# A change to a kernel

A Trainium2 kernel in raw Bass for eight cores. Each change is traced through the code before it is run; then its result is given, and at the end why.

## The reference

~~~python
import numpy as np
import jax
import jax.numpy as jnp
def _softmax(x, axis=-1):
    return jax.nn.softmax(x, axis=axis)
def _gelu(x):
    return jax.nn.gelu(x, approximate=True)
def _silu(x):
    return jax.nn.silu(x)
def _sigmoid(x):
    return jax.nn.sigmoid(x)
def _layernorm(x, axis=-1, eps=1e-5):
    m = jnp.mean(x, axis=axis, keepdims=True)
    v = jnp.var(x, axis=axis, keepdims=True)
    return (x - m) / jnp.sqrt(v + eps)
def _scatter_add(tgt, idx, src, axis=0):
    return tgt.at[idx].add(src)
def _segment_sum(src, seg, n):
    return jax.ops.segment_sum(src, seg, n)
kernel_name = 'mk_seq_preln_d1_jaxref_1024_ed0070'
def setup_inputs(seed: int = 0):
    np.random.seed(seed)
    _w = jnp.asarray
    def _L0_attn_setup():
        import jax, jax.numpy as jnp
        import numpy as np
        NUM_HEADS = 16
        USE_MASKING = True
        NEG_INF = -1000000000.0
        key = jax.random.key(seed)
        k1, k2 = jax.random.split(key)
        B, S, D = (2, 2048, 1024)
        x = jax.random.normal(k1, (B, S, D), dtype=jnp.float32)
        qkv_weights = jax.random.normal(k2, (D, 3 * D), dtype=jnp.float32) * (1.0 / np.sqrt(D))
        return {'x': x, 'qkv_weights': qkv_weights}
    _L0_attn_in = _L0_attn_setup()
    def _L0_ffn_setup():
        import jax, jax.numpy as jnp
        import numpy as np
        B, S, H = (2, 1024, 1024)
        DFF = 2048
        E = 8
        TOPK = 2
        def _expert_ffn(x, w1, b1, w2, b2, wg, bg, w3, b3):
            x1 = jnp.einsum('bsh,hf->bsf', x, w1) + b1
            x2 = jnp.einsum('bsh,hf->bsf', x, w2) + b2
            z = x1 * x2
            s = jax.nn.silu(jnp.einsum('bsf,fg->bsg', z, wg) + bg)
            return jnp.einsum('bsg,gh->bsh', s, w3) + b3
        key = jax.random.key(seed)
        ks = jax.random.split(key, 12)
        sc = 0.02
        return {'x': jax.random.normal(ks[0], (B, S, H), jnp.float32), 'gate_w': jax.random.normal(ks[1], (H, E), jnp.float32) * sc, 'gate_b': jnp.zeros((E,), jnp.float32), 'w1': jax.random.normal(ks[2], (E, H, DFF), jnp.float32) * sc, 'b1': jnp.zeros((E, DFF), jnp.float32), 'w2': jax.random.normal(ks[3], (E, H, DFF), jnp.float32) * sc, 'b2': jnp.zeros((E, DFF), jnp.float32), 'wg': jax.random.normal(ks[4], (E, DFF, DFF), jnp.float32) * sc, 'bg': jnp.zeros((E, DFF), jnp.float32), 'w3': jax.random.normal(ks[5], (E, DFF, H), jnp.float32) * sc, 'b3': jnp.zeros((E, H), jnp.float32)}
    _L0_ffn_in = _L0_ffn_setup()
    _d = {
        "L0_attn_x": _L0_attn_in["x"],
        "L0_attn_qkv_weights": _L0_attn_in["qkv_weights"],
        "L0_ffn_gate_w": _L0_ffn_in["gate_w"],
        "L0_ffn_gate_b": _L0_ffn_in["gate_b"],
        "L0_ffn_w1": _L0_ffn_in["w1"],
        "L0_ffn_b1": _L0_ffn_in["b1"],
        "L0_ffn_w2": _L0_ffn_in["w2"],
        "L0_ffn_b2": _L0_ffn_in["b2"],
        "L0_ffn_wg": _L0_ffn_in["wg"],
        "L0_ffn_bg": _L0_ffn_in["bg"],
        "L0_ffn_w3": _L0_ffn_in["w3"],
        "L0_ffn_b3": _L0_ffn_in["b3"],
    }
    _x0 = _d["L0_attn_x"]
    _d["L0_attn_x"] = jax.random.normal(jax.random.fold_in(jax.random.key(seed), 1), (4, 4096, 1024), dtype=_x0.dtype)
    del _x0
    return _d
def reference(L0_attn_x, L0_attn_qkv_weights, L0_ffn_gate_w, L0_ffn_gate_b, L0_ffn_w1, L0_ffn_b1, L0_ffn_w2, L0_ffn_b2, L0_ffn_wg, L0_ffn_bg, L0_ffn_w3, L0_ffn_b3):
    def _L0_attn_ref(x, qkv_weights):
        import jax, jax.numpy as jnp
        import numpy as np
        NUM_HEADS = 16
        USE_MASKING = True
        NEG_INF = -1000000000.0
        B, S, D = x.shape
        H = NUM_HEADS
        Dh = D // H
        qkv = jnp.einsum('bsd,de->bse', x, qkv_weights)
        qkv = qkv.reshape(-1, 3 * D)
        pre_q = qkv[:, 0 * D:1 * D].reshape(-1, S, H, Dh)
        pre_k = qkv[:, 1 * D:2 * D].reshape(-1, S, H, Dh)
        pre_v = qkv[:, 2 * D:3 * D].reshape(-1, S, H, Dh)
        q = jnp.transpose(pre_q, (0, 2, 1, 3)).reshape(-1, S, Dh)
        v = jnp.transpose(pre_v, (0, 2, 1, 3)).reshape(-1, S, Dh)
        k = jnp.transpose(pre_k, (0, 2, 3, 1)).reshape(-1, S, Dh)
        scale = jnp.asarray(np.sqrt(Dh), dtype=x.dtype)
        a = jnp.einsum('aib,ajb->aij', q, k) / scale
        if USE_MASKING:
            tril = jnp.tril(jnp.ones((S, S), dtype=x.dtype))[None]
            a = tril * a + NEG_INF * (1.0 - tril)
        a = jax.nn.softmax(a, axis=-1)
        heads = jnp.einsum('aij,ajb->aib', a, v)
        heads = heads.reshape(-1, H, S, Dh)
        heads = jnp.transpose(heads, (0, 2, 1, 3)).reshape(-1, S, D)
        return heads
    def _L0_ffn_ref(x, gate_w, gate_b, w1, b1, w2, b2, wg, bg, w3, b3):
        import jax, jax.numpy as jnp
        import numpy as np
        B, S, H = (2, 1024, 1024)
        DFF = 2048
        E = 8
        TOPK = 2
        def _expert_ffn(x, w1, b1, w2, b2, wg, bg, w3, b3):
            x1 = jnp.einsum('bsh,hf->bsf', x, w1) + b1
            x2 = jnp.einsum('bsh,hf->bsf', x, w2) + b2
            z = x1 * x2
            s = jax.nn.silu(jnp.einsum('bsf,fg->bsg', z, wg) + bg)
            return jnp.einsum('bsg,gh->bsh', s, w3) + b3
        logits = jnp.einsum('bsh,he->bse', x, gate_w) + gate_b
        topv, topi = jax.lax.top_k(logits, TOPK)
        probs = jax.nn.softmax(topv, axis=-1)
        out = jnp.zeros_like(x)
        for e in range(E):
            we = jnp.sum(probs * (topi == e), axis=-1)
            y = _expert_ffn(x, w1[e], b1[e], w2[e], b2[e], wg[e], bg[e], w3[e], b3[e])
            out = out + we[..., None] * y
        return out
    x = L0_attn_x
    x = x + _L0_attn_ref(_layernorm(x, axis=-1), L0_attn_qkv_weights)
    x = x + _L0_ffn_ref(_layernorm(x, axis=-1), L0_ffn_gate_w, L0_ffn_gate_b, L0_ffn_w1, L0_ffn_b1, L0_ffn_w2, L0_ffn_b2, L0_ffn_wg, L0_ffn_bg, L0_ffn_w3, L0_ffn_b3)
    return x
~~~

## The kernel

This version passes the check below. Parts that the changes do not touch are left out, as marked.

~~~python
import numpy as np
import ml_dtypes
import collections
from contextlib import ExitStack
import concourse.bass as bass
import concourse.mybir as mybir
from concourse.bass_utils import run_bass_kernel_spmd
F32 = mybir.dt.float32
BF16 = mybir.dt.bfloat16
I32 = mybir.dt.int32
AF = mybir.ActivationFunctionType
ALU = mybir.AluOpType
AX = mybir.AxisListType
B, S, D = 4, 4096, 1024
NH, DH = 16, 64
E, DFF = 8, 2048
NT = 16
NT_SEQ = 32
HC = 8
FC = DFF // 128
GC = DFF // 128
NEG = -1.0e9
NHP = NH // 2
NPB = 6
PLAG = 3
def attention_order():
    ev = []
    def put(time, kind, hp, a, h=0, b=0):
        ev.append((time, len(ev), kind, hp, a, h, b))
# ... lines 30 to 33 left out
    for hp in range(NHP):
# ... lines 35 to 65 left out
    for _, _, kind, hp, a, h, b in ev:
# ... lines 67 to 75 left out
ORDER = attention_order()
TAKEN = {"K": "a_k", "Q": "a_q", "V": "v_v", "M": "v_m", "T": "v_t", "S": "a_p", "X": "v_x"}
TB = 256
NTT = TB // 128
CAP = 2048 // TB
NBLK = 4096 // TB + E - 1
NCH = 20
CHUNK = 4096
CST = {}
_o = 0
for _n, _w in (("iota8", 8), ("kT", CAP), ("tri", 64), ("ib", NBLK), ("icp", NCH), ("pcol", 1)):
    CST[_n] = (_o, _o + _w)
    _o += _w
NCST = _o
SEMS = (
    "g_qkv", "g_gate", "g_ones", "g_vones", "q_const", "v_self",
    "v_var", "a_sd", "v_nb", "a_xn", "p_tr", "v_xT", "v_add", "a_sq",
    "p_k", "a_k0", "a_k", "p_q", "a_q", "p_v", "v_v", "p_m", "v_m", "v_nm", "p_t", "v_t",
    "p_s", "a_p", "p_pv", "a_oc", "p_x", "v_x",
    "q_x2d", "q_zero", "v_lg", "v_top", "a_sig", "v_oh", "p_rank", "v_idx",
    "g_xd", "q_xr", "p_xt", "v_xT2", "p_g", "g_cast",
    "p_a2", "p_a", "a_x2", "v_z", "p_b", "a_s", "p_c", "v_y", "v_out", "q_out",
)
def build_program():
    nc = bass.Bass("TRN2", target_bir_lowering=False)
    din = {}
    din["x_seq"] = nc.dram_tensor("x_seq", [NT_SEQ, 128, D], F32, kind="ExternalInput").ap()
    din["wq"] = nc.dram_tensor("wq", [NHP * 128, 2 * D], F32, kind="ExternalInput").ap()
    din["wk"] = nc.dram_tensor("wk", [NHP // 2 * 128, 2 * D], F32, kind="ExternalInput").ap()
    din["wv"] = nc.dram_tensor("wv", [NHP // 2 * 128, 2 * D], F32, kind="ExternalInput").ap()
    din["gate_w"] = nc.dram_tensor("gate_w", [D, E], F32, kind="ExternalInput").ap()
    din["gate_b"] = nc.dram_tensor("gate_b", [1, E], F32, kind="ExternalInput").ap()
    din["wtab"] = nc.dram_tensor("wtab", [E * NCH * 128, CHUNK], F32, kind="ExternalInput").ap()
    din["btab"] = nc.dram_tensor("btab", [E * 128, 48], F32, kind="ExternalInput").ap()
    din["b3"] = nc.dram_tensor("b3", [E, D], F32, kind="ExternalInput").ap()
    din["cst"] = nc.dram_tensor("cst", [128, NCST], F32, kind="ExternalInput").ap()
    din["cbf"] = nc.dram_tensor("cbf", [128, 7 * 128], BF16, kind="ExternalInput").ap()
    din["ident_f"] = nc.dram_tensor("ident_f", [128, 128], F32, kind="ExternalInput").ap()
    out_hbm = nc.dram_tensor("out", [NT, 128, D], F32, kind="ExternalOutput").ap()
    scr = {}
    scr["wq"] = nc.dram_tensor("scr_wq", [NHP * 128, 2 * D], BF16, kind="Internal").ap()
    scr["wk"] = nc.dram_tensor("scr_wk", [NHP // 2 * 128, 2 * D], BF16, kind="Internal").ap()
    scr["wv"] = nc.dram_tensor("scr_wv", [NHP // 2 * 128, 2 * D], BF16, kind="Internal").ap()
    scr["att"] = nc.dram_tensor("scr_att", [NT, 128, D], F32, kind="Internal").ap()
    scr["w"] = nc.dram_tensor("scr_w", [E * NCH * 128, CHUNK], BF16, kind="Internal").ap()
    scr["b3"] = nc.dram_tensor("scr_b3", [E, D], BF16, kind="Internal").ap()
    scr["x2"] = nc.dram_tensor("scr_x2", [NT, 128, D], F32, kind="Internal").ap()
    scr["xd"] = nc.dram_tensor("scr_xd", [NBLK * TB, D], BF16, kind="Internal").ap()
    scr["y"] = nc.dram_tensor("scr_y", [NBLK * TB, D], F32, kind="Internal").ap()
    with ExitStack() as ctx:
        sb = lambda n, s_, dt: ctx.enter_context(nc.sbuf_tensor(n, s_, dt))
        sm = {n: ctx.enter_context(nc.semaphore(n)) for n in SEMS}
        xst_sem = [ctx.enter_context(nc.semaphore(f"q_xst{j}")) for j in range(8)]
        wq_sem, wk_sem, wv_sem = (ctx.enter_context(nc.semaphore(f"q_w{j}")) for j in "qkv")
        att_sem = [ctx.enter_context(nc.semaphore(f"q_att{j}")) for j in range(2)]
        xo_sem = [ctx.enter_context(nc.semaphore(f"q_xo{j}")) for j in range(NT)]
        w_sem = [ctx.enter_context(nc.semaphore(f"g_w{c}")) for c in range(NCH)]
        b_sem = [ctx.enter_context(nc.semaphore(f"g_b{j}")) for j in range(2)]
        b3_sem = [ctx.enter_context(nc.semaphore(f"g_b3{j}")) for j in range(2)]
        y_sem = [ctx.enter_context(nc.semaphore(f"q_y{j}")) for j in range(2 * NTT)]
        x2l_sem = [ctx.enter_context(nc.semaphore(f"q_x2l{j}")) for j in range(4)]
        ga_sem = [ctx.enter_context(nc.semaphore(f"g_ga{j}")) for j in range(4)]
        gb_sem = [ctx.enter_context(nc.semaphore(f"g_gb{j}")) for j in range(4)]
        st_sem = [ctx.enter_context(nc.semaphore(f"q_st{j}")) for j in range(4)]
# ... lines 140 to 152 left out
        idx3 = sb("idx3", [128, NBLK], I32)
        actx = ctx.enter_context(ExitStack())
        asb = lambda n, s_, dt: actx.enter_context(nc.sbuf_tensor(n, s_, dt))
        aps = lambda n, s_, dt: actx.enter_context(nc.psum_tensor(n, s_, dt))
        xn1T = asb("xn1T", [128, HC * S], BF16)
        xn1T_v = xn1T[:, :].rearrange("p (c t) -> p c t", c=HC)
        vS = [asb(f"vS{j}", [128, NT_SEQ * 192], BF16) for j in range(3)]
        wq_sl = asb("wq_sl", [128, 2 * D], BF16)
        wk_sl = asb("wk_sl", [128, 2 * D], BF16)
        wv_sl = asb("wv_sl", [128, 2 * D], BF16)
        zero_sb = asb("zero_sb", [128, D], BF16)
        with ExitStack() as lctx:
            lsb = lambda n, s_, dt: lctx.enter_context(nc.sbuf_tensor(n, s_, dt))
            xst = [lsb(f"xst{j}", [128, D], F32) for j in range(8)]
            xnb = [lsb(f"xnb{j}", [128, D], BF16) for j in range(6)]
            bns = lsb("bns", [128, 48], F32)
            mv = [lsb(f"mv{j}", [128, 8], F32) for j in range(2)]
            sd1 = [lsb(f"sd1{j}", [128, 12], F32) for j in range(2)]
            psTR = [lctx.enter_context(nc.psum_tensor(f"psTR{j}", [128, 1024], BF16)) for j in range(4)]
        ident_f = asb("identf_sb", [128, 128], F32)
        kT = [asb(f"kT{j}", [128, S], BF16) for j in range(4)]
        qT = [asb(f"qT{j}", [128, 2 * NT * 128], BF16) for j in range(2)]
        nM = [asb(f"nM{j}", [128, 1024], BF16) for j in range(4)]
        pT = [asb(f"pT{j}", [128, 1024], BF16) for j in range(NPB)]
        ot = [asb(f"ot{j}", [128, 512], F32) for j in range(3)]
        att = [asb(f"att{j}", [128, 512], F32) for j in range(2)]
        nmc = [asb(f"nmc{j}", [128, 1024], BF16) for j in range(2)]
        pm = [asb(f"pm{j}", [128, 32], F32) for j in range(2)]
        nmx = asb("nmx", [128, 8], F32)
        rl = asb("rl", [128, 8], F32)
        ring = [aps(f"ring{j}", [128, 1024], F32) for j in range(3)]
        acc = aps("acc", [128, 1024], F32)
        actx.close()
        with ExitStack() as l2ctx:
            l2sb = lambda n, s_, dt: l2ctx.enter_context(nc.sbuf_tensor(n, s_, dt))
            l2ps = lambda n, s_, dt: l2ctx.enter_context(nc.psum_tensor(n, s_, dt))
# ... lines 189 to 212 left out
        fsb = lambda n, s_, dt: ctx.enter_context(nc.sbuf_tensor(n, s_, dt))
# ... lines 214 to 221 left out
        with ExitStack() as wctx:
            wbuf = [wctx.enter_context(nc.sbuf_tensor(f"wbuf{c}", [128, CHUNK], BF16)) for c in range(NCH)]
        psA1 = [ctx.enter_context(nc.psum_tensor(f"psA1{j}", [128, 512], F32)) for j in range(2)]
        psA2 = [ctx.enter_context(nc.psum_tensor(f"psA2{j}", [128, 512], F32)) for j in range(2)]
        psB = [ctx.enter_context(nc.psum_tensor(f"psB{j}", [128, 512], F32)) for j in range(2)]
        psC = [ctx.enter_context(nc.psum_tensor(f"psC{j}", [128, 512], F32)) for j in range(2)]
# ... lines 228 to 230 left out
        def cc(name):
            return cst[:, CST[name][0]:CST[name][1]]
        def te(buf):
            return buf[:, :].rearrange("p (t e) -> p t e", e=E)
        def per_tile(ap):
            return ap.rearrange("p (t o) -> p t o", o=1).broadcast_to([128, NT, E])
        def per_expert(ap, n):
            return ap.rearrange("p (o e) -> p o e", o=1).broadcast_to([128, n, E])
        def sync_program(q):
            q.dma_start(out=cbf[:, :], in_=din["cbf"]).then_inc(sm["q_const"], 16)
            q.dma_start(out=cst[:, :], in_=din["cst"]).then_inc(sm["q_const"], 16)
            for n in range(NT_SEQ):
                if n >= 8:
                    q.wait_ge(sm["a_xn"], n - 7)
                q.dma_start(out=xst[n % 8][:, :], in_=din["x_seq"][n]).then_inc(xst_sem[n % 8], 16)
            def load_q(hp):
                q.dma_start(out=wq_sl[:, :], in_=scr["wq"][hp * 128:(hp + 1) * 128, :]).then_inc(wq_sem, 16)
            def load_k(p2):
                q.dma_start(out=wk_sl[:, :], in_=scr["wk"][p2 * 128:(p2 + 1) * 128, :]).then_inc(wk_sem, 16)
            def load_v(p2):
                q.dma_start(out=wv_sl[:, :], in_=scr["wv"][p2 * 128:(p2 + 1) * 128, :]).then_inc(wv_sem, 16)
            def store_att(hp):
                for g in range(4):
                    n = hp * 4 + g
                    q.wait_ge(sm["v_x"], 2 * n + 2)
                    q.dma_start(out=scr["att"][4 * g:4 * g + 4, :, hp * 128:(hp + 1) * 128].rearrange("a p d -> p a d"),
                                in_=att[n % 2][:, :].rearrange("p (a d) -> p a d", a=4)).then_inc(att_sem[n % 2], 16)
            q.wait_ge(sm["g_qkv"], 48)
            load_k(0)
            load_q(0)
            load_v(0)
            q.wait_ge(sm["v_xT"], NT_SEQ)
            q.dma_start(out=ident_f[:, :], in_=din["ident_f"]).then_inc(sm["q_const"], 16)
            q.wait_ge(sm["g_ones"], 2)
            q.dma_start(out=scr["xd"].rearrange("(n p) d -> p n d", p=128),
                        in_=zero_sb[:, :].rearrange("p (o d) -> p o d", o=1).broadcast_to(
                            [128, NBLK * NTT, D])).then_inc(sm["q_zero"], 16)
            for hp in range(NHP):
                if hp % 2 == 0 and hp + 2 < NHP:
                    q.wait_ge(sm["p_k"], 16 * (hp // 2 + 1))
                    load_k(hp // 2 + 1)
                if hp + 1 < NHP:
                    q.wait_ge(sm["p_q"], 8 * (hp + 1))
                    load_q(hp + 1)
                if hp:
                    store_att(hp - 1)
                if hp % 2 and hp + 1 < NHP:
                    q.wait_ge(sm["p_v"], 16 * (hp // 2 + 1))
                    load_v(hp // 2 + 1)
            store_att(NHP - 1)
            for j in range(2):
                q.wait_ge(att_sem[j], 16 * NHP * 2)
            for i in range(NT):
                q.dma_start(out=x2[:, i * D:(i + 1) * D], in_=din["x_seq"][2 * i]).then_inc(xo_sem[i], 16)
                q.dma_start(out=atl[i][:, :], in_=scr["att"][i]).then_inc(xo_sem[i], 16)
            for i in range(NT):
                q.wait_ge(sm["v_add"], i + 1)
                q.dma_start(out=scr["x2"][i], in_=x2[:, i * D:(i + 1) * D]).then_inc(sm["q_x2d"], 16)
            q.wait_ge(sm["g_xd"], 32 * 16)
            q.wait_ge(sm["q_x2d"], 16 * NT)
            def load_rows(b):
                q.dma_start(out=xrow[:, :].rearrange("p (t d) -> p t d", t=NTT),
                            in_=scr["xd"][b * TB:(b + 1) * TB, :].rearrange("(t p) d -> p t d", p=128)
                            ).then_inc(sm["q_xr"], 16)
            load_rows(0)
            for b in range(NBLK):
                if b + 1 < NBLK:
                    q.wait_ge(sm["p_xt"], NTT * (b + 1))
                    load_rows(b + 1)
                for m in range(2 * NTT):
                    hh, tt = m // NTT, m % NTT
                    q.wait_ge(sm["v_y"], b * 2 * NTT + m + 1)
                    r = b * TB + tt * 128
                    q.dma_start(out=scr["y"][r:r + 128, hh * 512:(hh + 1) * 512],
                                in_=y_sb[:, tt * D + hh * 512:tt * D + (hh + 1) * 512]).then_inc(y_sem[m], 16)
            q.wait_ge(sm["p_c"], NBLK * 2 * NTT)
            for i in range(NT + 2):
                if i < NT:
                    j = i % 4
                    if i >= 4:
                        q.wait_ge(st_sem[j], 16 * (i // 4))
                    q.dma_start(out=xo[j][:, :], in_=scr["x2"][i]).then_inc(x2l_sem[j], 16)
                if i >= 2:
                    n = i - 2
                    q.wait_ge(sm["v_out"], n + 1)
                    q.dma_start(out=out_hbm[n], in_=xo[n % 4][:, :]).then_inc(st_sem[n % 4], 16)
            for j in range(4):
                q.wait_ge(st_sem[j], 16 * (NT // 4))
        def gpsimd_program(g):
            g.dma_start(out=scr["wk"], in_=din["wk"]).then_inc(sm["g_qkv"], 16)
            g.dma_start(out=scr["wq"], in_=din["wq"]).then_inc(sm["g_qkv"], 16)
            g.dma_start(out=scr["wv"], in_=din["wv"]).then_inc(sm["g_qkv"], 16)
            g.dma_start(out=gb_sb[:, :], in_=din["gate_b"]).then_inc(sm["g_gate"], 16)
            g.dma_start(out=gw_sb[:, :].rearrange("p (c e) -> p c e", c=HC),
                        in_=din["gate_w"].rearrange("(c p) e -> p c e", p=128)).then_inc(sm["g_gate"], 16)
            g.memset(ones_sb[:, :], 1.0).then_inc(sm["g_ones"], 1)
            g.memset(zero_sb[:, :], 0.0).then_inc(sm["g_ones"], 1)
            for j in range(3):
                g.memset(vS[j][:, :].rearrange("p (t f) -> p t f", f=192)[:, :, 64:128], 1.0).then_inc(sm["g_vones"], 1)
            g.wait_ge(sm["g_gate"], 32)
            g.wait_ge(sm["a_xn"], NT_SEQ)
            g.dma_start(out=scr["b3"], in_=din["b3"]).then_inc(sm["g_cast"], 16)
            rows = 4 * 128
            for n in range(E * NCH // 4):
                g.wait_ge(sm["g_cast"], 16 * (n + 1))
                g.dma_start(out=scr["w"][n * rows:(n + 1) * rows, :],
                            in_=din["wtab"][n * rows:(n + 1) * rows, :]).then_inc(sm["g_cast"], 16)
            g.wait_ge(sm["g_cast"], 16 * (E * NCH // 4 + 1))
            g.wait_ge(sm["q_zero"], 16)
            g.wait_ge(sm["a_xn"], NT_SEQ + NT)
            g.wait_ge(sm["v_idx"], 1)
            for i in range(NT):
                for dst in (dst1, dst2):
                    g.indirect_dma_start(out=scr["xd"], out_offset=bass.IndirectOffsetOnAxis(ap=dst[:, i:i + 1], axis=0),
                                         in_=xn2[:, i * D:(i + 1) * D], in_offset=None).then_inc(sm["g_xd"], 16)
            last_row = g.to_reg(E * NCH * 128 - 1)
            g.wait_ge(sm["g_xd"], 32 * 16)
            g.wait_ge(sm["q_x2d"], 16 * NT)
            for b in range(NBLK):
                j = b % 2
                if b >= 2:
                    g.wait_ge(sm["a_s"], GC * (b - 1))
                    g.wait_ge(sm["v_z"], FC * (b - 1))
                    g.wait_ge(sm["p_c"], 2 * NTT * (b - 1))
                g.indirect_dma_start(out=bias[j][:, :], out_offset=None, in_=din["btab"],
                                     in_offset=bass.IndirectOffsetOnAxis(ap=idxb[:, b:b + 1], axis=0)
                                     ).then_inc(b_sem[j], 16)
                g.indirect_dma_start(out=b3r[j][:, :], out_offset=None, in_=scr["b3"],
                                     in_offset=bass.IndirectOffsetOnAxis(ap=idx3[0:2, b:b + 1], axis=0)
                                     ).then_inc(b3_sem[j], 16)
                for c in range(NCH):
# ... lines 362 to 365 left out
                    elif b:
                        g.wait_ge(sm["p_c"], 2 * NTT * (b - 1) + NTT * ((c - 16) // 2 + 1))
                    g.indirect_dma_start(out=wbuf[c][:, :], out_offset=None, in_=scr["w"],
                                         in_offset=bass.IndirectOffsetOnAxis(
                                             ap=idxw[:, b * NCH + c:b * NCH + c + 1], axis=0),
                                         bounds_check=last_row, oob_is_err=False
                                         ).then_inc(w_sem[c], 16)
            g.wait_ge(sm["p_c"], NBLK * 2 * NTT)
            for m in range(2 * NTT):
                g.wait_ge(y_sem[m], 16 * NBLK)
# ... lines 376 to 385 left out
        def tensor_program(t):
            t.wait_ge(sm["q_const"], 32)
            for n in range(NT_SEQ):
                t.wait_ge(sm["a_xn"], n + 1)
                if n >= 4:
                    t.wait_ge(sm["v_xT"], n - 3)
# ... lines 392 to 394 left out
                ins.then_inc(sm["p_tr"], 1)
            t.wait_ge(sm["v_xT"], NT_SEQ)
            t.wait_ge(sm["g_vones"], 3)
            t.wait_ge(sm["q_const"], 48)
            count = collections.Counter()
            for kind, hp, a, h, b, slot, before in ORDER:
                if before:
                    t.wait_ge(sm[TAKEN[before[0]]], before[1])
                ps = ring[slot] if slot is not None else acc
                kb, qb, vb = kT[hp % 4], qT[hp % 2], vS[hp % 3]
                n4 = hp * 4 + a
                if kind == "K":
                    t.wait_ge(wk_sem, 16 * (hp // 2 + 1))
                    for k in range(2):
                        tok = (2 * a + k) * 128
                        for hc in range(HC):
                            ins = t.matmul(ps[:, k * 256:(k + 1) * 256], xn1T_v[:, hc, tok:tok + 128],
                                           wk_sl[:, hc * 256:(hc + 1) * 256], start=(hc == 0 and k == 0),
                                           stop=(hc == HC - 1 and k == 1))
                    ins.then_inc(sm["p_k"], 1)
                elif kind == "Q":
                    t.wait_ge(wq_sem, 16 * (hp + 1))
                    for hc in range(HC):
                        own = xn1T_v[:, hc, a * 1024:(a + 1) * 1024].rearrange("p (j o t) -> p j o t", o=2, t=128)
                        ins = t.matmul(ps[:, 0:512].rearrange("p (j t) -> p j t", t=128),
                                       wq_sl[:, hc * 256 + h * 128:hc * 256 + h * 128 + 128],
                                       own[:, :, 0, :], start=(hc == 0), stop=(hc == HC - 1))
                    ins.then_inc(sm["p_q"], 1)
                elif kind == "V":
                    t.wait_ge(wv_sem, 16 * (hp // 2 + 1))
                    for k in range(2):
                        for hc in range(HC):
                            tok = xn1T_v[:, hc, a * 256:(a + 1) * 256].rearrange("p (x r) -> p x r", r=2)
                            ins = t.matmul(ps[:, k * 256:(k + 1) * 256], tok[:, :, k],
                                           wv_sl[:, hc * 256:(hc + 1) * 256], start=(hc == 0 and k == 0),
                                           stop=(hc == HC - 1 and k == 1))
                    ins.then_inc(sm["p_v"], 1)
# ... lines 432 to 489 left out
                else:
# ... lines 491 to 495 left out
                    ins.then_inc(sm["p_x"], 1)
            t.wait_ge(sm["g_gate"], 32)
            t.wait_ge(sm["g_ones"], 1)
            for i in range(NT):
                sl, n = i % 2, NT_SEQ + i
                t.wait_ge(sm["a_xn"], n + 1)
                if i >= 2:
                    t.wait_ge(sm["v_xT"], n - 1)
# ... lines 504 to 508 left out
                if i >= 2:
                    t.wait_ge(sm["v_lg"], i - 1)
                for hc in range(HC):
                    t.matmul(psG[sl][:, 0:E], xn2T[sl][:, hc * 128:(hc + 1) * 128],
                             gw_sb[:, hc * 8:(hc + 1) * 8], start=(hc == 0), stop=False)
                t.matmul(psG[sl][:, 0:E], ones_sb[0:1, :], gb_sb[0:1, :],
                         start=False, stop=True).then_inc(sm["p_g"], 1)
            t.wait_ge(sm["v_oh"], 1)
            t.matmul(psR[:, 0:NT * E], tri_sb, ohs[:, :], start=True, stop=False)
            for i in range(NT - 1):
                t.matmul(psR[:, (i + 1) * E:NT * E].rearrange("p (t e) -> p t e", e=E), ones_sb[:, :],
                         per_expert(ohs[:, i * E:(i + 1) * E], NT - 1 - i), start=False, stop=(i == NT - 2))
            for i in range(NT):
                ins = t.matmul(psN[:, 0:E], ones_sb[:, :], ohs[:, i * E:(i + 1) * E],
                               start=(i == 0), stop=(i == NT - 1))
            ins.then_inc(sm["p_rank"], 1)
            def rows_back(b, tt):
                if tt == 0:
                    t.wait_ge(sm["q_xr"], 16 * (b + 1))
                if b >= 2:
                    t.wait_ge(sm["v_y"], (b - 1) * 2 * NTT)
                for hc in range(HC):
                    ins = t.transpose(psC[tt % 2][:, :].bitcast(BF16)[:, hc * 128:(hc + 1) * 128],
                                      xrow[:, tt * D + hc * 128: tt * D + (hc + 1) * 128], ident_bf)
                ins.then_inc(sm["p_xt"], 1)
            t.wait_ge(sm["v_idx"], 1)
            for tt in range(NTT):
                rows_back(0, tt)
            for b in range(NBLK):
                x = xT[b % 2]
                t.wait_ge(sm["v_xT2"], NTT * (b + 1))
                for f in range(FC):
                    j, m = f % 2, b * FC + f
# ... lines 542 to 546 left out
                    for ps, wb in ((psA2, wbuf[f // 4 * 2 + 1]), (psA1, wbuf[f // 4 * 2])):
                        for hc in range(HC):
                            o = hc * 512 + (f % 4) * 128
                            ins = t.matmul(ps[j][:, 0:TB], wb[:, o:o + 128], x[:, hc * TB:(hc + 1) * TB],
                                           start=(hc == 0), stop=(hc == HC - 1))
                        ins.then_inc(sm["p_a2" if ps is psA2 else "p_a"], 1)
                for gc in range(GC):
                    j, m = gc % 2, b * GC + gc
# ... lines 555 to 567 left out
                if b + 1 < NBLK:
                    t.wait_ge(sm["v_xT2"], NTT * (b + 2))
                t.wait_ge(b3_sem[b % 2], 16 * (b // 2 + 1))
                for m in range(2 * NTT):
# ... lines 572 to 586 left out
        def vector_program(v):
            own = [0]
            def step(ins):
                ins.then_inc(sm["v_self"], 1)
                own[0] += 1
            def settle():
                v.wait_ge(sm["v_self"], own[0])
            def stats(n4):
                for k in range(4):
# ... lines 596 to 606 left out
            def scales(n4):
                v.wait_ge(sm["a_sd"], n4 + 1)
                step(v.reciprocal(sd1[n4 % 2][:, 4:8], sd1[n4 % 2][:, 0:4]))
                settle()
                v.scalar_tensor_tensor(sd1[n4 % 2][:, 8:12],
                                       mv[n4 % 2][:, :].rearrange("p (k o) -> p k o", o=2)[:, :, 0], -1.0,
                                       sd1[n4 % 2][:, 4:8], ALU.mult, ALU.mult).then_inc(sm["v_nb"], 1)
            stats(0)
            for n4 in range(NT_SEQ // 4):
# ... lines 616 to 618 left out
                for n in range(n4 * 4, n4 * 4 + 4):
                    v.wait_ge(sm["p_tr"], n + 1)
                    v.tensor_copy(xn1T_v[:, :, n * 128:(n + 1) * 128],
                                  psTR[n % 4][:, :].rearrange("p (c q2) -> p c q2", c=HC)).then_inc(sm["v_xT"], 1)
            v.wait_ge(sm["v_xT"], NT_SEQ)
            v.wait_ge(sm["g_vones"], 3)
            for j in range(2):
                step(v.memset(nmc[j][:, :], 0.0))
            done = collections.Counter()
            for kind, hp, a, h, b, slot, before in ORDER:
# ... lines 629 to 641 left out
                elif kind == "M":
# ... lines 643 to 646 left out
                    v.tensor_reduce(p4[:, a % 4, h, b:b + 1],
                                    ps[:, :].rearrange("p (r f) -> p r f", r=2)[:, :, 0:w],
                                    AX.XY, ALU.max).then_inc(sm["v_m"], 1)
                    if a % 4 == 3 and h == 1 and b == a // 4:
                        g = a // 4
                        nx = nmx[:, :].rearrange("p (t h) -> p t h", h=2)
                        nc5 = nmc[n4 % 2][:, :].rearrange("p (h t r c) -> p t h r c", t=4, h=2, r=2)
                        v.wait_ge(sm["v_m"], done["M"])
                        step(v.tensor_reduce(nx, p4[:, :, :, 0:g + 1], AX.X, ALU.max, negate=True))
                        settle()
                        if n4 >= 2:
# ... lines 658 to 668 left out
                    v.tensor_copy(nM[n4 % 4][:, :], ps[:, 0:512].bitcast(BF16)).then_inc(sm["v_t"], 1)
                elif kind == "X":
                    n8 = n4 * 2 + h
                    p3 = ps[:, 0:512].rearrange("p (t f) -> p t f", f=128)
                    r4 = rl[:, h * 4:h * 4 + 4]
                    v.wait_ge(sm["p_x"], n8 + 1)
                    if n4 >= 2:
                        v.wait_ge(att_sem[n4 % 2], 16 * (n4 // 2))
                    step(v.reciprocal(r4, p3[:, :, 64 if h == 0 else 0]))
                    settle()
                    v.tensor_tensor(att[n4 % 2][:, :].rearrange("p (t h f) -> p t h f", h=2, f=64)[:, :, h, :],
                                    p3[:, :, h * 64:h * 64 + 64],
                                    r4.rearrange("p (t o) -> p t o", o=1).broadcast_to([128, 4, 64]),
                                    ALU.mult).then_inc(sm["v_x"], 1)
            def residual(i4):
                for i in range(4 * i4, 4 * i4 + 4):
                    v.wait_ge(xo_sem[i], 32)
                    v.scalar_tensor_tensor(x2[:, i * D:(i + 1) * D], x2[:, i * D:(i + 1) * D], 1.0, atl[i][:, :],
                                           ALU.mult, ALU.add, accum_out=sm1[:, i:i + 1]).then_inc(sm["v_add"], 1)
            def col(k, i4):
                return st2[:, k * NT + 4 * i4:k * NT + 4 * i4 + 4]
            settle()
            v.wait_ge(sm["v_x"], 8 * NHP)
            residual(0)
            for i4 in range(NT // 4):
# ... lines 694 to 700 left out
                v.tensor_tensor(col(2, i4), col(1, i4), col(2, i4), ALU.subtract).then_inc(sm["v_var"], 1)
                v.wait_ge(sm["a_sd"], NT_SEQ // 4 + i4 + 1)
                step(v.reciprocal(col(3, i4), col(2, i4)))
                settle()
# ... lines 705 to 708 left out
                for i in range(4 * i4, 4 * i4 + 4):
                    v.wait_ge(sm["p_tr"], NT_SEQ + i + 1)
                    v.tensor_copy(xn2T[i % 2][:, :], psT2[i % 2][:, :]).then_inc(sm["v_xT"], 1)
                    v.wait_ge(sm["p_g"], i + 1)
                    v.tensor_copy(lg[:, i * E:(i + 1) * E], psG[i % 2][:, 0:E]).then_inc(sm["v_lg"], 1)
            v.wait_ge(sm["v_lg"], NT)
            m1, m2 = top[:, 0:NT], top[:, NT:2 * NT]
            fst = top[:, 2 * NT:3 * NT]
            for src, mx, oh in ((lg, m1, oh1), (lg2, m2, oh2)):
# ... lines 718 to 728 left out
                if oh is oh1:
                    step(v.scalar_tensor_tensor(lg2[:, :], oh1[:, :], -1.0e30, lg[:, :], ALU.mult, ALU.add))
                    settle()
            v.tensor_tensor(ohs[:, :], oh1[:, :], oh2[:, :], ALU.add).then_inc(sm["v_oh"], 1)
            step(v.tensor_tensor(tw[:, 0:NT], m1, m2, ALU.subtract))
            v.tensor_tensor(tw[:, NT:2 * NT], m2, m1, ALU.subtract).then_inc(sm["v_top"], 1)
            v.wait_ge(sm["p_rank"], 1)
            cnt, nblk, cend, base = (e8[:, k * E:(k + 1) * E] for k in range(4))
            step(v.tensor_copy(cnt, psN[:, 0:E]))
# ... lines 738 to 781 left out
            settle()
            v.tensor_copy(dst2[:, :], m2).then_inc(sm["v_idx"], 1)
            def rows_kept(b, tt):
                v.wait_ge(sm["p_xt"], b * NTT + tt + 1)
                v.tensor_copy(xT[b % 2][:, :].rearrange("p (c q2) -> p c q2", c=HC)[:, :, tt * 128:(tt + 1) * 128],
                              psC[tt % 2][:, :].bitcast(BF16).rearrange("p (c q2) -> p c q2", c=HC)
                              ).then_inc(sm["v_xT2"], 1)
            for tt in range(NTT):
                rows_kept(0, tt)
            for b in range(NBLK):
# ... lines 792 to 802 left out
                for m in range(2 * NTT):
                    hh, tt = m // NTT, m % NTT
                    v.wait_ge(sm["p_c"], b * 2 * NTT + m + 1)
                    if b:
                        v.wait_ge(y_sem[m], 16 * b)
                    v.tensor_copy(y_sb[:, tt * D + hh * 512:tt * D + (hh + 1) * 512],
                                  psC[m % 2][:, :]).then_inc(sm["v_y"], 1)
            v.wait_ge(sm["a_sig"], 1)
            for i in range(NT):
                j = i % 4
# ... lines 813 to 820 left out
        def scalar_program(a):
            def roots(n4, buf):
                a.wait_ge(sm["v_var"], n4 + 1)
                a.activation(buf, buf, AF.Sqrt).then_inc(sm["a_sd"], 1)
            roots(0, sd1[0][:, 0:4])
            for n4 in range(NT_SEQ // 4):
                a.wait_ge(sm["v_nb"], n4 + 1)
                for k in range(4):
                    n = n4 * 4 + k
                    if n >= 6:
                        a.wait_ge(sm["p_tr"], n - 5)
                    a.activation(xnb[n % 6][:, :], xst[n % 8][:, :], AF.Identity, bias=sd1[n4 % 2][:, 8 + k:9 + k],
                                 scale=sd1[n4 % 2][:, 4 + k:5 + k]).then_inc(sm["a_xn"], 1)
                if n4 + 1 < NT_SEQ // 4:
                    roots(n4 + 1, sd1[(n4 + 1) % 2][:, 0:4])
            a.wait_ge(sm["v_xT"], NT_SEQ)
            done = collections.Counter()
            for kind, hp, g, h, b, slot, before in ORDER:
                done[kind] += 1
                ps = ring[slot] if slot is not None else acc
                if kind == "K":
                    a.wait_ge(sm["p_k"], done["K"])
                    for k in range(2):
# ... lines 844 to 869 left out
            def squares(i4):
                for i in range(4 * i4, 4 * i4 + 4):
                    a.wait_ge(sm["v_add"], i + 1)
                    if i:
                        a.wait_ge(sm["a_sq"], i)
                    a.activation(junk2[:, :], x2[:, i * D:(i + 1) * D], AF.Square,
                                 accum_out=sq1[:, i:i + 1]).then_inc(sm["a_sq"], 1)
            squares(0)
            for i4 in range(NT // 4):
                roots(NT_SEQ // 4 + i4, st2[:, 2 * NT + 4 * i4:2 * NT + 4 * i4 + 4])
                a.wait_ge(sm["v_nb"], NT_SEQ // 4 + i4 + 1)
                for i in range(4 * i4, 4 * i4 + 4):
                    a.activation(xn2[:, i * D:(i + 1) * D], x2[:, i * D:(i + 1) * D], AF.Identity,
                                 bias=st2[:, 4 * NT + i:4 * NT + i + 1],
                                 scale=st2[:, 3 * NT + i:3 * NT + i + 1]).then_inc(sm["a_xn"], 1)
                if i4 + 1 < NT // 4:
                    squares(i4 + 1)
            a.wait_ge(sm["v_top"], 1)
            a.activation(tw[:, :], tw[:, :], AF.Sigmoid).then_inc(sm["a_sig"], 1)
            a.wait_ge(sm["v_idx"], 1)
            for b in range(NBLK):
                bs = bias[b % 2]
# ... lines 892 to 899 left out
                for gc in range(GC):
                    m = b * GC + gc
                    a.wait_ge(sm["p_b"], m + 1)
                    if gc == 0 and b:
                        a.wait_ge(sm["p_c"], 2 * NTT * b)
                    a.activation(s_sb[:, gc * TB:(gc + 1) * TB], psB[gc % 2][:, 0:TB], AF.Silu,
                                 bias=bs[:, 32 + gc:33 + gc]).then_inc(sm["a_s"], 1)
# ... lines 907 to 913 left out
_CACHE = {}
def _get_program():
    if "nc" not in _CACHE:
        _CACHE["nc"] = build_program()
    return _CACHE["nc"]
# ... lines 919 to 925 left out
    wv = np.ascontiguousarray(wv3.reshape(HC, 128, NHP // 2, 256).transpose(2, 1, 0, 3))
# ... lines 927 to 932 left out
    for n, nm in ((0, "w1"), (1, "w2")):
# ... lines 934 to 937 left out
    for n, nm in ((0, "b1"), (1, "b2"), (2, "bg")):
        btab[:, :, n * 16:(n + 1) * 16] = arr(nm).reshape(E, 16, 128).transpose(0, 2, 1)
    cst = np.empty((128, NCST), np.float32)
    for nm, val in (("iota8", np.arange(E)), ("kT", TB * np.arange(CAP)), ("tri", np.tril(np.ones((E, E))).reshape(-1)),
                    ("ib", np.arange(NBLK)), ("icp", None), ("pcol", np.arange(128)[:, None])):
# ... lines 943 to 965 left out
        wq = wq3.reshape(HC, 128, NHP, 2, 64)[..., b_of[p]].transpose(2, 1, 0, 3, 4)
        wqs.append(np.ascontiguousarray(np.stack([wq, wq], axis=4)).reshape(NHP * 128, 2 * D))
        wk = wk3.reshape(HC, 128, NHP // 2, 4, 64)[..., d_of[p]].transpose(2, 1, 0, 3, 4)
# ... lines 969 to 986 left out
~~~

## The check

Each version is built for the chip and then run in the instruction-level simulator with its race detector on. The run must end, and the outputs must be finite and agree with the reference within bounds. A version can fail by a data race, a semaphore race, a deadlock, NaN or inf, wrong values, a read of memory that it has not written, or a refusal by the build. The simulator fills memory that was never written with NaN and refuses most reads of bytes that still belong to an earlier tile. The race detector takes semaphore waits and drains, with what follows from them, as order. Queue order serves between TensorE's matmuls and transposes, except in the row-tile case below; on another engine it does not order a compute instruction's write after an earlier compute instruction's read, whatever the distance. It also counts as data races, when nothing orders them, two engines on one PSUM bank and 32-partition quadrant, reads included; two matmuls from different row tiles of one tiling mode into one bank and quadrant; and two Pool instructions in which different Q7 cores both read or both write the same 16 partitions, the cores being counted from each operand's start partition. A wait on an engine's compute instruction covers its earlier compute instructions. Most reads of SBUF or PSUM bytes last written under another tensor's name are refused, padding included.

## Change 1, to the kernel above

~~~diff
--- before.py
+++ after.py
@@ -88,11 +88,11 @@
     _o += _w
 NCST = _o
 SEMS = (
-    "g_qkv", "g_gate", "g_ones", "g_vones", "q_const", "v_self",
+    "g_wk0", "g_wq0", "g_wv0", "g_qkv", "g_gate", "g_ones", "g_vones", "q_const", "v_self",
     "v_var", "a_sd", "v_nb", "a_xn", "p_tr", "v_xT", "v_add", "a_sq",
     "p_k", "a_k0", "a_k", "p_q", "a_q", "p_v", "v_v", "p_m", "v_m", "v_nm", "p_t", "v_t",
     "p_s", "a_p", "p_pv", "a_oc", "p_x", "v_x",
-    "q_x2d", "q_zero", "v_lg", "v_top", "a_sig", "v_oh", "p_rank", "v_idx",
+    "q_x2d", "v_lg", "v_top", "a_sig", "v_oh", "p_rank", "v_idx",
     "g_xd", "q_xr", "p_xt", "v_xT2", "p_g", "g_cast",
     "p_a2", "p_a", "a_x2", "v_z", "p_b", "a_s", "p_c", "v_y", "v_out", "q_out",
 )
@@ -127,7 +127,7 @@
         sm = {n: ctx.enter_context(nc.semaphore(n)) for n in SEMS}
         xst_sem = [ctx.enter_context(nc.semaphore(f"q_xst{j}")) for j in range(8)]
         wq_sem, wk_sem, wv_sem = (ctx.enter_context(nc.semaphore(f"q_w{j}")) for j in "qkv")
-        att_sem = [ctx.enter_context(nc.semaphore(f"q_att{j}")) for j in range(2)]
+        att_sem = [ctx.enter_context(nc.semaphore(f"q_att{j}")) for j in range(4)]
         xo_sem = [ctx.enter_context(nc.semaphore(f"q_xo{j}")) for j in range(NT)]
         w_sem = [ctx.enter_context(nc.semaphore(f"g_w{c}")) for c in range(NCH)]
         b_sem = [ctx.enter_context(nc.semaphore(f"g_b{j}")) for j in range(2)]
@@ -160,7 +160,6 @@
         wq_sl = asb("wq_sl", [128, 2 * D], BF16)
         wk_sl = asb("wk_sl", [128, 2 * D], BF16)
         wv_sl = asb("wv_sl", [128, 2 * D], BF16)
-        zero_sb = asb("zero_sb", [128, D], BF16)
         with ExitStack() as lctx:
             lsb = lambda n, s_, dt: lctx.enter_context(nc.sbuf_tensor(n, s_, dt))
             xst = [lsb(f"xst{j}", [128, D], F32) for j in range(8)]
@@ -175,7 +174,7 @@
         nM = [asb(f"nM{j}", [128, 1024], BF16) for j in range(4)]
         pT = [asb(f"pT{j}", [128, 1024], BF16) for j in range(NPB)]
         ot = [asb(f"ot{j}", [128, 512], F32) for j in range(3)]
-        att = [asb(f"att{j}", [128, 512], F32) for j in range(2)]
+        att = [asb(f"att{j}", [128, 512], F32) for j in range(4)]
         nmc = [asb(f"nmc{j}", [128, 1024], BF16) for j in range(2)]
         pm = [asb(f"pm{j}", [128, 32], F32) for j in range(2)]
         nmx = asb("nmx", [128, 8], F32)
@@ -254,17 +253,10 @@
                     n = hp * 4 + g
                     q.wait_ge(sm["v_x"], 2 * n + 2)
                     q.dma_start(out=scr["att"][4 * g:4 * g + 4, :, hp * 128:(hp + 1) * 128].rearrange("a p d -> p a d"),
-                                in_=att[n % 2][:, :].rearrange("p (a d) -> p a d", a=4)).then_inc(att_sem[n % 2], 16)
-            q.wait_ge(sm["g_qkv"], 48)
-            load_k(0)
-            load_q(0)
-            load_v(0)
+                                in_=att[n % 4][:, :].rearrange("p (a d) -> p a d", a=4)).then_inc(att_sem[n % 4], 16)
             q.wait_ge(sm["v_xT"], NT_SEQ)
             q.dma_start(out=ident_f[:, :], in_=din["ident_f"]).then_inc(sm["q_const"], 16)
-            q.wait_ge(sm["g_ones"], 2)
-            q.dma_start(out=scr["xd"].rearrange("(n p) d -> p n d", p=128),
-                        in_=zero_sb[:, :].rearrange("p (o d) -> p o d", o=1).broadcast_to(
-                            [128, NBLK * NTT, D])).then_inc(sm["q_zero"], 16)
+            q.wait_ge(sm["g_qkv"], 48)
             for hp in range(NHP):
                 if hp % 2 == 0 and hp + 2 < NHP:
                     q.wait_ge(sm["p_k"], 16 * (hp // 2 + 1))
@@ -272,14 +264,14 @@
                 if hp + 1 < NHP:
                     q.wait_ge(sm["p_q"], 8 * (hp + 1))
                     load_q(hp + 1)
-                if hp:
-                    store_att(hp - 1)
                 if hp % 2 and hp + 1 < NHP:
                     q.wait_ge(sm["p_v"], 16 * (hp // 2 + 1))
                     load_v(hp // 2 + 1)
+                if hp:
+                    store_att(hp - 1)
             store_att(NHP - 1)
-            for j in range(2):
-                q.wait_ge(att_sem[j], 16 * NHP * 2)
+            for j in range(4):
+                q.wait_ge(att_sem[j], 16 * NHP)
             for i in range(NT):
                 q.dma_start(out=x2[:, i * D:(i + 1) * D], in_=din["x_seq"][2 * i]).then_inc(xo_sem[i], 16)
                 q.dma_start(out=atl[i][:, :], in_=scr["att"][i]).then_inc(xo_sem[i], 16)
@@ -317,18 +309,19 @@
             for j in range(4):
                 q.wait_ge(st_sem[j], 16 * (NT // 4))
         def gpsimd_program(g):
-            g.dma_start(out=scr["wk"], in_=din["wk"]).then_inc(sm["g_qkv"], 16)
-            g.dma_start(out=scr["wq"], in_=din["wq"]).then_inc(sm["g_qkv"], 16)
-            g.dma_start(out=scr["wv"], in_=din["wv"]).then_inc(sm["g_qkv"], 16)
+            for buf, nm, sem in ((wk_sl, "wk", sm["g_wk0"]), (wq_sl, "wq", sm["g_wq0"]), (wv_sl, "wv", sm["g_wv0"])):
+                g.dma_start(out=buf[:, :], in_=din[nm][0:128, :]).then_inc(sem, 16)
             g.dma_start(out=gb_sb[:, :], in_=din["gate_b"]).then_inc(sm["g_gate"], 16)
             g.dma_start(out=gw_sb[:, :].rearrange("p (c e) -> p c e", c=HC),
                         in_=din["gate_w"].rearrange("(c p) e -> p c e", p=128)).then_inc(sm["g_gate"], 16)
             g.memset(ones_sb[:, :], 1.0).then_inc(sm["g_ones"], 1)
-            g.memset(zero_sb[:, :], 0.0).then_inc(sm["g_ones"], 1)
             for j in range(3):
                 g.memset(vS[j][:, :].rearrange("p (t f) -> p t f", f=192)[:, :, 64:128], 1.0).then_inc(sm["g_vones"], 1)
             g.wait_ge(sm["g_gate"], 32)
-            g.wait_ge(sm["a_xn"], NT_SEQ)
+            g.wait_ge(sm["a_xn"], NT_SEQ - 8)
+            for nm in ("wq", "wk", "wv"):
+                g.dma_start(out=scr[nm][128:, :], in_=din[nm][128:, :]).then_inc(sm["g_qkv"], 16)
+            g.wait_ge(sm["g_qkv"], 48)
             g.dma_start(out=scr["b3"], in_=din["b3"]).then_inc(sm["g_cast"], 16)
             rows = 4 * 128
             for n in range(E * NCH // 4):
@@ -336,7 +329,6 @@
                 g.dma_start(out=scr["w"][n * rows:(n + 1) * rows, :],
                             in_=din["wtab"][n * rows:(n + 1) * rows, :]).then_inc(sm["g_cast"], 16)
             g.wait_ge(sm["g_cast"], 16 * (E * NCH // 4 + 1))
-            g.wait_ge(sm["q_zero"], 16)
             g.wait_ge(sm["a_xn"], NT_SEQ + NT)
             g.wait_ge(sm["v_idx"], 1)
             for i in range(NT):
@@ -404,7 +396,7 @@
                 kb, qb, vb = kT[hp % 4], qT[hp % 2], vS[hp % 3]
                 n4 = hp * 4 + a
                 if kind == "K":
-                    t.wait_ge(wk_sem, 16 * (hp // 2 + 1))
+                    t.wait_ge(wk_sem if hp else sm["g_wk0"], 16 * max(1, hp // 2))
                     for k in range(2):
                         tok = (2 * a + k) * 128
                         for hc in range(HC):
@@ -413,7 +405,7 @@
                                            stop=(hc == HC - 1 and k == 1))
                     ins.then_inc(sm["p_k"], 1)
                 elif kind == "Q":
-                    t.wait_ge(wq_sem, 16 * (hp + 1))
+                    t.wait_ge(wq_sem if hp else sm["g_wq0"], 16 * max(1, hp))
                     for hc in range(HC):
                         own = xn1T_v[:, hc, a * 1024:(a + 1) * 1024].rearrange("p (j o t) -> p j o t", o=2, t=128)
                         ins = t.matmul(ps[:, 0:512].rearrange("p (j t) -> p j t", t=128),
@@ -421,7 +413,7 @@
                                        own[:, :, 0, :], start=(hc == 0), stop=(hc == HC - 1))
                     ins.then_inc(sm["p_q"], 1)
                 elif kind == "V":
-                    t.wait_ge(wv_sem, 16 * (hp // 2 + 1))
+                    t.wait_ge(wv_sem if hp else sm["g_wv0"], 16 * max(1, hp // 2))
                     for k in range(2):
                         for hc in range(HC):
                             tok = xn1T_v[:, hc, a * 256:(a + 1) * 256].rearrange("p (x r) -> p x r", r=2)
@@ -672,11 +664,11 @@
                     p3 = ps[:, 0:512].rearrange("p (t f) -> p t f", f=128)
                     r4 = rl[:, h * 4:h * 4 + 4]
                     v.wait_ge(sm["p_x"], n8 + 1)
-                    if n4 >= 2:
-                        v.wait_ge(att_sem[n4 % 2], 16 * (n4 // 2))
+                    if n4 >= 4:
+                        v.wait_ge(att_sem[n4 % 4], 16 * (n4 // 4))
                     step(v.reciprocal(r4, p3[:, :, 64 if h == 0 else 0]))
                     settle()
-                    v.tensor_tensor(att[n4 % 2][:, :].rearrange("p (t h f) -> p t h f", h=2, f=64)[:, :, h, :],
+                    v.tensor_tensor(att[n4 % 4][:, :].rearrange("p (t h f) -> p t h f", h=2, f=64)[:, :, h, :],
                                     p3[:, :, h * 64:h * 64 + 64],
                                     r4.rearrange("p (t o) -> p t o", o=1).broadcast_to([128, 4, 64]),
                                     ALU.mult).then_inc(sm["v_x"], 1)
~~~

### Trace

1. Hunks in order.
 - SEMS: adds `g_wk0`, `g_wq0`, `g_wv0`, drops `q_zero`.
 - `att_sem`: 2 to 4.
 - `zero_sb` [128, 1024] BF16 is removed.
 - `att`: 2 to 4 buffers of 2048 bytes per partition.
 - `store_att` indexes `n % 4`; the first `load_k/q/v(0)` go; the `g_ones` wait and the zero DMA into `scr["xd"]` go; the `g_qkv` wait moves.
 - Sync loop: `load_v` now precedes `store_att`; the final waits cover 4 semaphores.
 - Pool: casts the first weight slices straight into `wk_sl`, `wq_sl`, `wv_sl`; the rest goes to `scr` after `a_xn` 24; the `zero_sb` memset and the `q_zero` wait go.
 - TensorE K, Q, V waits change; vector X uses 4 `att` slots.

2. First slices. `g.dma_start(out=buf[:, :], in_=din[nm][0:128, :])` moves F32 [128, 2048] into BF16 [128, 2048]. The Trainium skill ties a casting DMA to the GpSimd queue, and this one is there. Each has its own semaphore, raised to 16. TensorE at hp=0 waits `g_wk0` for 16*max(1,0)=16, and likewise for Q and V. No earlier tensor is printed under these buffers. Written under their own names before the read: closed.

3. Later K, Q, V counts. A K event covers two 128-token tiles and 256 columns, so 16 events serve a pair of hp, which agrees with `p_k` 16*(hp//2+1). K and V therefore belong to even hp.
 - hp=2: `wk_sem` 16*1, and `load_k(1)` is now its first increment.
 - hp=6: 16*3, the third load.
 - Q at hp=1: `wq_sem` 16, from `load_q(1)`; hp=7: 112, seventh load.
 The reload of `wk_sl` waits `p_k` 16, hence follows both the hp=0 reads and, through TensorE's wait, the Pool DMA. Counts agree.

4. Do the reloads read written DRAM? `load_k(1)` reads rows 128:256 of `scr["wk"]`; Pool writes `scr[nm][128:, :]`, and Sync waits `g_qkv` 48, the total of all three, before the loop. Rows 0:128 of the three scratches stay unwritten, but loads run only for index 1 and above. Pool's own wait is for `a_xn` 24, which rises from the first layer norm without needing those weights. No cycle.

5. Attention slots. Vector X at n4=4 waits `att_sem[0]` 16, the store of n=0; n4=31 waits `att_sem[3]` 112, the seven stores 3, 7, ..., 27. Sync's final wait is 16*8=128 for each j, and 32 stores over 4 semaphores give 8 each. The next store on a slot waits `v_x` from the X that waited for the previous store, so no two DMAs share a semaphore in flight. Closed by `q.wait_ge(sm["v_x"], 2 * n + 2)`.

6. Could the reordered Sync loop deadlock? The event builder is left out in part. At hp=1, Sync now waits `p_v` 16 before `store_att(0)`; X at n4=4 needs that store. All V of pair 0 serve the last causal group of hp=0, which reads all 32 key tiles and precedes X at n4=4. At hp=3 the wait is `p_v` 32, needed by hp=2's last group, before X n4=12. The `p_q` and `p_k` waits ahead of the store were already there, while the old X at n4=2 needed a store from the hp=1 iteration; the new n4=4 asks later. No cycle appears.

7. Space. In the attention phase per partition: xn1T 65536, vS 36864, three weight slices 12288, ident_f 512, kT 32768, qT 16384, nM 8192, pT 12288, ot 6144, att 8192, nmc 4096, pm 256, nmx and rl 64. Total 203584 bytes, against about 212992 usable. Permanent tensors partly lie in omitted lines; cbf 1792, cst 496, and an idxw of 460 entries (1840) plus small ones leave a few KiB. Net growth is 4096-2048=2048 bytes. The full total cannot be formed; nothing printed exceeds the limit.

8. Removed `g_ones` and `q_zero`. TensorE waits `g_ones` for 1, and the `ones_sb` memset still gives 1. The wait on `q_zero` ordered the zero fill against the scatter, so dropping both leaves no race. The question left is who else writes the filled bytes.

9. `scr["xd"]` has NBLK*TB rows. NBLK = 4096//256 + 8 - 1 = 23, so 5888 rows. The remaining writer is the indirect scatter: `for i in range(NT): for dst in (dst1, dst2)`, 32 DMAs of 128 rows, 4096 rows at most. At least 1792 rows of this Internal DRAM tensor get no write. The omitted Pool lines lie in the weight-gather loop and after the final y waits; neither spot precedes the first `load_rows(0)`.

10. Are those rows read? `load_rows(b)` takes `scr["xd"][b * TB:(b + 1) * TB, :]`, and Sync's loop issues it for b=0, 1, ..., 22 with no condition. Rows 0:256, then a middle trip 2816:3072, then 5632:5888: every one of the 5888 rows is read. Whatever the routing, 1792 of them are unwritten: padding inside an expert's last block, or whole unused blocks. The wait `g_xd` 512 covers only the scatter.

11. What then becomes of them? `rows_back` transposes `xrow` through TensorE, and the result enters the expert matmuls, including Silu. Under the check an unwritten byte is NaN, so nonfinite values would follow into `psC`, `xT`, `psA1` and onwards if nothing refused the read. The final combination may gather only the assigned rows, so a finite output is conceivable if nothing checked the intermediate data; but the read of unwritten memory has taken place already.

12. Forecast. Weights, `att` rotation and Sync order closed on counts. The one fault is certain on every schedule: `load_rows` reads at least 1792 rows of `scr["xd"]` that no instruction writes now that the zero fill is gone. It is met first as a read of never-written memory; NaN on the way is the next reading of the same fault. A pass would need the check to overlook padding rows.

Verdict before the run: it reads memory that it has not written, or goes out of bounds (chance of passing: 8 in 100).

### Result

The version produced NaN or inf.

~~~text
NonfiniteError: scr_xd has 27648 nan elements, 10.546875%
~~~

## Trying a fix

Steps 9 to 11 found it: 27648 of `scr_xd`'s elements are 27 rows of `D`, and 10.546875% makes the refused read 256 rows, one `load_rows` block. A repair can write every row of `scr["xd"]` with finite data before the scatter; casting `x_seq` needs no `zero_sb`.

~~~diff
--- before.py
+++ after.py
@@ -93,5 +93,5 @@
     "p_k", "a_k0", "a_k", "p_q", "a_q", "p_v", "v_v", "p_m", "v_m", "v_nm", "p_t", "v_t",
     "p_s", "a_p", "p_pv", "a_oc", "p_x", "v_x",
-    "q_x2d", "v_lg", "v_top", "a_sig", "v_oh", "p_rank", "v_idx",
+    "q_x2d", "g_fill", "v_lg", "v_top", "a_sig", "v_oh", "p_rank", "v_idx",
     "g_xd", "q_xr", "p_xt", "v_xT2", "p_g", "g_cast",
     "p_a2", "p_a", "a_x2", "v_z", "p_b", "a_s", "p_c", "v_y", "v_out", "q_out",
@@ -330,4 +330,11 @@
                             in_=din["wtab"][n * rows:(n + 1) * rows, :]).then_inc(sm["g_cast"], 16)
             g.wait_ge(sm["g_cast"], 16 * (E * NCH // 4 + 1))
+            for b in range(NBLK):
+                if b:
+                    g.wait_ge(sm["g_fill"], 16 * b)
+                s0 = b * NTT % NT_SEQ
+                g.dma_start(out=scr["xd"][b * TB:(b + 1) * TB, :].rearrange("(n p) d -> n p d", p=128),
+                            in_=din["x_seq"][s0:s0 + NTT]).then_inc(sm["g_fill"], 16)
+            g.wait_ge(sm["g_fill"], 16 * NBLK)
             g.wait_ge(sm["a_xn"], NT_SEQ + NT)
             g.wait_ge(sm["v_idx"], 1)
~~~

The 23 casts write all 5888 rows, and `g_fill` 368 puts them before every scatter, which `g_xd` 512 puts before `load_rows(0)`. Source slices stay within 32 tiles, no SBUF is added, and the fill waits on nothing from attention. Padding rows now carry finite inputs instead of zeros; the final gather, left out, likely takes assigned rows only. The other risk is a second fault in the new Sync order or in space. Chance of passing: 86 in 100.

The patched version passed the check.

The run confirms that writing all 5888 rows before the scatters closes the fault, in the simulator and not on a chip, and that the printed part of the change holds. The patch cures the fault. The `g_fill` waits between disjoint blocks order more than the data needs: the wait for 368 alone puts every fill before the scatters, though that form was not run. Padding rows carry input values, which rests on a guess that the left-out final gather skips them. The fill could also precede the weight casts.

## Why change 1 failed

The deciding rule comes from the check's text: never-written memory is filled with NaN, so a load without a condition needs every row it covers written, whatever the routing fills. The passing kernel was protected by its Sync fill from `zero_sb` and by Pool's `g.wait_ge(sm["q_zero"], 16)` before the scatter.

On a chip the rows would hold leftover bytes. Finite leftovers stay in padding rows if the combine, partly left out, gathers only assigned rows. Whether NaN leftovers would spread is not settled here.

The trace in hindsight. The cause was reached, but the kind of failure named first was not the one reported. Steps 9 and 10 decided it.

Step 12 is false in the kind of failure that it ranked first: the message is a `NonfiniteError` on `scr_xd`, and step 12 ranked NaN second. The place it named, the `load_rows` read, fits the message, whose percentage is 27 rows out of 256.

Steps 3 and 5 and the printed sum of step 7 recount correctly, 203584 bytes included. Step 6 rested on the left-out event order and step 7 on left-out tensors. The patched version keeps the four `att` slots, the direct weight casts and the new Sync order, adds no SBUF and passes, which settles those doubts for the simulator. Step 11's path beyond `xrow` was not run with NaN.

To carry over. When a zero fill of a scatter target is removed, compare the rows the scatter can write with the rows later loads read unconditionally, padding rows included. In this simulator an unwritten DRAM row holds NaN, and here it was reported as a `NonfiniteError`, likely at the load.
